# A change to a kernel

A Trainium2 kernel in raw Bass. Each change is traced through the code before it is run; then its result is given, and at the end why.

## The inputs

From the reference program:

~~~python
kernel_name = 'mk_sandwich_d1_jaxref_r4_c8e2fa'
_drawn_inputs = setup_inputs
def setup_inputs(seed: int=0):
    np.random.seed(seed)
    _w = jnp.asarray
    def _L0_attn_setup():
        import jax, jax.numpy as jnp
        import numpy as np
        B, N, D = (2, 512, 256)
        H = 16
        HD = D // H
        ROPE_BASE = 10000.0
        def _rotate_half(t):
            t = t.reshape(*t.shape[:-1], -1, 2)
            x1, x2 = (t[..., 0], t[..., 1])
            return jnp.stack((-x2, x1), axis=-1).reshape(*t.shape[:-2], -1)
        def _apply_rope(t, cos, sin):
            return t * cos + _rotate_half(t) * sin
        key = jax.random.key(seed)
        ks = jax.random.split(key, 5)
        s = 0.02
        return {'x': jax.random.normal(ks[0], (B, N, D), dtype=jnp.float32), 'qkv_w': jax.random.normal(ks[1], (3 * D, D), dtype=jnp.float32) * s, 'qkv_b': jax.random.normal(ks[2], (3 * D,), dtype=jnp.float32) * s, 'proj_w': jax.random.normal(ks[3], (D, D), dtype=jnp.float32) * s, 'proj_b': jax.random.normal(ks[4], (D,), dtype=jnp.float32) * s}
    _L0_attn_in = _L0_attn_setup()
    def _L0_ffn_setup():
        import jax, jax.numpy as jnp
        import numpy as np
        D_MODEL, D_FF, RANK = (256, 1024, 64)
        B, S = (4, 1024)
        key = jax.random.key(seed)
        ks = jax.random.split(key, 7)
        return {'x': jax.random.normal(ks[0], (B, S, D_MODEL), dtype=jnp.float32), 'U1': jax.random.normal(ks[1], (D_MODEL, RANK), dtype=jnp.float32) * 0.02, 'V1': jax.random.normal(ks[2], (RANK, D_FF), dtype=jnp.float32) * 0.02, 'b1': jnp.zeros((D_FF,), dtype=jnp.float32), 'U2': jax.random.normal(ks[3], (D_FF, RANK), dtype=jnp.float32) * 0.02, 'V2': jax.random.normal(ks[4], (RANK, D_MODEL), dtype=jnp.float32) * 0.02, 'b2': jnp.zeros((D_MODEL,), dtype=jnp.float32)}
    _L0_ffn_in = _L0_ffn_setup()
    _d = {'L0_attn_x': _L0_attn_in['x'], 'L0_attn_qkv_w': _L0_attn_in['qkv_w'], 'L0_attn_qkv_b': _L0_attn_in['qkv_b'], 'L0_attn_proj_w': _L0_attn_in['proj_w'], 'L0_attn_proj_b': _L0_attn_in['proj_b'], 'L0_ffn_U1': _L0_ffn_in['U1'], 'L0_ffn_V1': _L0_ffn_in['V1'], 'L0_ffn_b1': _L0_ffn_in['b1'], 'L0_ffn_U2': _L0_ffn_in['U2'], 'L0_ffn_V2': _L0_ffn_in['V2'], 'L0_ffn_b2': _L0_ffn_in['b2']}
    _x0 = _d['L0_attn_x']
    _d['L0_attn_x'] = jax.random.normal(jax.random.fold_in(jax.random.key(seed), 1), (8, 1024, 256), dtype=_x0.dtype)
    del _x0
    return _d
def setup_inputs(seed=0):
    import zlib
    import numpy as np
    out = dict(_drawn_inputs(seed))
    spreads = {'L0_ffn_b1': (0.0, 0.1), 'L0_ffn_b2': (0.0, 0.1)}
    factors = {'L0_ffn_U1': 3.368, 'L0_ffn_V1': 3.797}
    for name, (base, spread) in spreads.items():
        noise = np.random.default_rng([zlib.crc32(name.encode()), seed]).standard_normal(out[name].shape)
        drawn = base * np.exp(spread * noise) if base else spread * noise
        out[name] = jnp.asarray(drawn.astype(out[name].dtype))
    for name, factor in factors.items():
        out[name] = (out[name] * factor).astype(out[name].dtype)
    return out
~~~

## The kernel

This version passes the check below. Parts that the changes do not touch are left out, as marked.

~~~python
import collections
import numpy as np
import concourse.bass as bass
from concourse import mybir
from contextlib import ExitStack
class Waits:
    def __init__(self, engine):
        self.engine, self.known = engine, {}
    def wait_ge(self, sem, value):
        if value > self.known.get(id(sem), 0):
            self.known[id(sem)] = value
            self.engine.wait_ge(sem, value)
NB, NT, D, FF, RK = 8, 1024, 256, 1024, 64
# ... lines 14 to 20 left out
MAXES = [(2, 0), (6, 1), (3, 0), (1, 0), (4, 0), (5, 0), (6, 0), (5, 1), (7, 0), (7, 1), (0, 0), (4, 1)]
FIRST = [(t, 0) for t in range(4)] + [m for m in MAXES if m[0] >= 4]
ROWS, SHIFT = 48, 50
# ... lines 24 to 27 left out
def reach(g, s):
    t, half = (MAXES if g else FIRST)[s]
# ... lines 30 to 33 left out
def open_end(g, s):
    t, half, _, _ = reach(g, s)
# ... lines 36 to 45 left out
def pace(columns):
    work = [[2 * len(u) * n + EACH for u in units(n)] for n in columns]
    total, at, out = sum(map(sum, work)), 0, []
    for w in work:
        out.append([])
        for x in w:
            out[-1].append(EVEN * (at / total * SLOTS) + (1 - EVEN) * (len(out) - 1 + (len(out[-1])) / 2))
            at += x
# ... lines 54 to 71 stand in the diff
        def when(name, n=0, gap=0.5):
            return DUE[name][c] + gap * n
        at += [(when("ln_stats", j), ("ln_stats", b, c, j)) for j in range(4)]
        at += [(when("ln_dev"), (n, b, c)) for n in ("ln_dev", "ln_pow", "ln_shift")]
        at += [(when("ln_rows", j), ("ln_rows", b, c, j)) for j in range(4)]
        at += [(when("xt", k, 1), ("xt", b, c, k)) for k in range(2)]
        for p in range(2):
            at += [(when(f"qk{p}", m, 1), ("qk", b, c, 2 * p + m)) for m in range(2)]
            at += [(when(f"rope{p}", n, 1), ("rope", b, c, p, n)) for n in range(3)]
            at += [(when(f"{n}{p}"), (n, b, c, p)) for n in ("round", "rest", "send")]
# ... lines 82 to 85 left out
    at = [(z + DUE["proj"][c] + q, ("proj", b, c, 2 * q)) for q in range(2)]
# ... lines 87 to 93 left out
    at = [(20.5, ("fold",))]
# ... lines 95 to 123 left out
    return sorted(at, key=lambda a: a[0])
# ... lines 125 to 127 left out
    at = [(358.25, (n,)) for n in ("f_load", "f_zero", "f_fill")] + [(373, ("f_weights",))]
# ... lines 129 to 154 left out
def needs(step):
# ... lines 156 to 158 left out
    if what in ("ln_stats", "ln_dev", "ln_pow", "ln_shift", "ln_rows"):
        b, c = at[:2]
        last = (b, 0) if c else (b - 1, 1)
        return {"ln_stats": [("load_x", b), ("ln_dev", *last)], "ln_dev": [("ln_stats", b, c, 3), ("ln_shift", *last)],
                "ln_pow": [("ln_dev", b, c), ("ln_rows", *last, 3)], "ln_shift": [("ln_pow", b, c), ("ln_rows", *last, 3)],
                "ln_rows": [("ln_shift", b, c), ("xt", *last, 1)]}[what]
    if what == "xt":
        return [("ln_rows", *at[:2], 3)]
    if what == "xt_out":
        return [("xt", *at), ("values", at[0] - 1, 6)]
    if what == "qk":
# ... lines 170 to 176 stand in the diff
    if what == "round":
        return [("rope", *at, 2)]
    if what == "rest":
# ... lines 180 to 188 stand in the diff
        return [("xt_out", b, 1, 1), ("qk", b, 1, 3)]
    if what == "values_out":
# ... lines 191 to 197 stand in the diff
    if what == "max_out":
        return [("max", *at), ("chain_b", at[0] - 2)]
    if what == "chain_a":
# ... lines 201 to 215 left out
    if what in ("select", "product"):
        g, s = at
        last = ("exp", g, s, len(units(width(s)[3])) - 1)
# ... lines 219 to 238 left out
    if what in ("y_stats", "y_dev", "y_pow", "y_shift", "y_rows", "residual", "store"):
# ... lines 240 to 243 left out
    if what in ("fold_out",):
        return [("fold", *at)]
    return forward_needs(what, at)
def forward_needs(what, at):
    last = NB - 1
    if what in ("f_load", "f_zero"):
# ... lines 250 to 309 left out
for engine, names in (
        ("PE", "xt qk values fold max chain_turn score product proj f_turn f_u1 up down f_y"),
# ... lines 312 to 324 stand in the diff
        return rope_by(*at[:3])
    if what == "round":
        return round_by(*at)
    if what in ("f_norm", "f_res"):
        last = at[0] == NB - 1 and at[2] == int(what == "f_norm")
        return {"f_norm": ("ACT", "DVE"), "f_res": ("POOL", "DVE")}[what][last]
# ... lines 331 to 333 left out
COST = {"xt": 440, "qk": 1730, "values": 1730, "fold": 870, "chain_turn": 110, "proj": 1730,
        "f_turn": 440, "f_u1": 1730, "up": 660, "down": 870, "f_y": 870,
        "ln_rows": 500, "xt_out": 500, "qk_out": 590, "values_out": 500, "chain_turn_out": 200, "ot_copy": 500,
        "y_rows": 500, "f_turn_out": 500, "gelu": 600, "q_out": 500,
# ... lines 338 to 344 stand in the diff
LATE = {"PE": 270, "ACT": 160, "DVE": 60, "POOL": 60, "SP": 2500, "send": 4500, "load_group": 4000, "load_x": 9000,
        "att_load": 5000, "store": 6000}
SWITCH, LOAD_ROWS, STAY, SLACK = 200, 100, 1.5, 0
def cost(step):
    what, *at = step
    if what in ("score", "max", "exp", "max_out"):
# ... lines 351 to 353 left out
            return 80 + 830 * 2 * pairs * n // 1000
        if what == "max_out":
# ... lines 356 to 361 stand in the diff
def tiling(step):
    return {"score": "rows", "max": "rows", "up": "rows", "f_y": "rows", "product": "columns", "down": "halves", "f_u1": "halves"}.get(
        step[0], "columns" if step[0] in ("qk", "values", "fold", "proj") else "whole")
def order_of_work():
    due, queues = {}, {}
    for t, step in due_times() + forward_times():
        due[step] = t
        queues.setdefault((taker(step), step[0]), collections.deque()).append(step)
    of = {}
    for engine, name in queues:
# ... lines 372 to 377 left out
    bank, after, holds = {}, {}, {}
    mode = None
# ... lines 380 to 393 left out
        if step[0] in ("score", "max"):
# ... lines 395 to 397 left out
        elif step[0] in ("xt", "qk", "values") and step[1] == 0:
# ... lines 399 to 401 left out
        elif step[0] in TAKEN:
# ... lines 403 to 412 left out
        for engine, heads in of.items():
# ... lines 414 to 434 left out
        (start, _, q, banks), engine = best
        step = q.popleft()
# ... lines 437 to 450 left out
        if step[0] in EMPTIES:
# ... lines 452 to 457 left out
def block_kernel(nc, x, w_qkv, b_qk, b_v, w_proj, b_proj, u1, v1, b1, u2, v2, b2,
# ... lines 459 to 462 left out
    split = nc.dram_tensor("split_parts", (2, 2, 2, 16, 16, NT), fp32, kind="Internal").ap()
    mid = nc.dram_tensor("block_mid", (NB * NT, D), fp32, kind="Internal").ap()
# ... lines 465 to 467 left out
    ORDER, BANK, AFTER = order_of_work()
    NTH = {}
    for steps in ORDER.values():
        counts = {}
        for step in steps:
# ... lines 473 to 479 stand in the diff
        def sem(name):
            return ctx.enter_context(nc.semaphore(name))
        with ExitStack() as mem:
# ... lines 483 to 486 left out
            EO = sb("EO", [128, 4, 512])
            TA = sb("TA", [128, 2, 512])
            TB = sb("TB", [128, 2, 512])
            PARTS = sb("PARTS", [128, 4, 512], fp32r)
            WQ = sb("WQ", [128, 2, 768])
            COS = sb("COS", [128, NT])
            SIN = sb("SIN", [128, NT])
            X = [sb("X0", [128, 8, D]), None, sb("X2", [128, 8, D])]
            QK = [None] * 3
            for i in (2, 0, 1):
                QK[i] = sb(f"QK{i}", [128, 2, 2, NT], fp32r)
            PB = [sb(f"PB{i}", [128, 4, 512]) for i in range(4)]
            VL = [sb(f"VL{i}", [128, 4, 25, 16]) for i in range(2)]
            VU = sb("VU", [128, 4, 25, 16])
            BQ = sb("BQ", [128, 4])
            BQS = sb("BQS", [128, 4])
# ... lines 503 to 509 left out
            RS = sb("RS", [128, 4])
            NM = sb("NM", [128, 4])
# ... lines 512 to 519 left out
            YS = [sb(f"Y{i}", [128, 4, D]) for i in range(2)]
# ... lines 521 to 528 left out
            YRS = [sb(f"YRS{i}", [128, 4]) for i in range(2)]
            YNM = [sb(f"YNM{i}", [128, 4]) for i in range(2)]
# ... lines 531 to 552 left out
        YF = [[sb(f"F_Y{n}{i}", [128, 8] + w) for n, w in (("ST", [6]), ("MV", [2]), ("VE", []), ("RS", []), ("NM", []))]
# ... lines 554 to 558 left out
        RING = ctx.enter_context(nc.psum_tensor("RING", [128, 6, 512], fp32))
        PV = ctx.enter_context(nc.psum_tensor("PV", [128, 512], fp32))
        MI = ctx.enter_context(nc.psum_tensor("MI", [128, 512], fp32))
        BANKS = [MI[:, :]] + [RING[:, i, :] for i in range(6)]
        TP, QP = RING[:, 5, :], RING[:, 4, :]
        GP, YP = [[RING[:, 2 * i + a, :] for a in range(2)] for i in range(2)], [PV, MI]
        s_wt, s_wq, s_tab, s_wp = sem("s_bias_eye"), sem("s_w_qkv"), sem("s_tables"), sem("s_w_proj")
# ... lines 566 to 577 stand in the diff
        o_mi = {n: sem(f"o_{n}") for n in TAKEN}
        r_t, r_r, r_l = ({e: sem(f"{e}_{n}") for e in ("POOL", "DVE")} for n in ("products", "rope", "rest"))
        c_hi = {e: sem(f"{e}_rounded") for e in ("ACT", "DVE")}
        g_ones = sem("g_ones")
        p_max, v_max, v_chain = sem("p_max"), sem("v_max"), sem("v_chain")
        p_score, a_exp, g_sel = sem("p_score"), sem("a_exp"), sem("g_select")
        p_pv, a_ot, v_inv, g_att = sem("p_values_sum"), sem("a_out_copy"), sem("v_inverse"), sem("g_scaled")
        v_yst, v_yag, v_yve, v_ynm = sem("v_y_stats"), sem("v_y_aggregates"), sem("v_y_variance"), sem("v_y_shift")
        g_yrs, a_yn, g_res = sem("g_y_pow"), sem("a_y_norm"), sem("g_residual")
        f_w, f_c, f_v1s = sem("f_weights"), sem("f_consts"), sem("f_v1_parts")
        f_x = [sem(f"f_x{i}") for i in range(5)]
        f_st, f_ag, f_ve, f_nm, f_pow, f_xh = (sem(f"f_{n}") for n in ("stats", "aggregates", "variance", "shift", "pow", "xhat"))
        f_t, f_xt, f_u1, f_hi, f_lo, f_v1, f_g = (sem(f"f_{n}") for n in ("turn", "xt", "u1", "high", "low", "v1", "gelu"))
        f_u2, f_q, f_v2, f_y, f_yst, f_yag = (sem(f"f_{n}") for n in ("u2", "q", "v2", "y", "y_stats", "y_aggregates"))
# ... lines 592 to 597 stand in the diff
            if step[0] == "max":
                return v_max, NTH[("max_out",) + step[1:]]
            if step[0] == "score":
# ... lines 601 to 604 left out
        def rotation(b, c, p):
            ta, tb = TA[:, :, :], TB[:, :, :]
            if rope_by(b, c, p) == "DVE":
                ta, tb = (Y[:, :, :].rearrange("p a d -> p (a d)").rearrange("p (a t) -> p a t", a=2) for Y in YS)
            return ta, tb
        def table(tab, c):
# ... lines 611 to 620 stand in the diff
        SCORED = [sum(len(units(width(i)[3])) for i in range(s + 1)) for s in range(SLOTS)]
        SELECTS = [sum(diagonal(i) for i in range(s + 1)) for s in range(SLOTS)]
        def rotate(e, w, b, c, p, n):
            by = rope_by(b, c, p)
            ta, tb = rotation(b, c, p)
            turn = -(-NTH["rope", b, c, p, n] // 3)
            if n == 0:
# ... lines 628 to 646 stand in the diff
            w = Waits(e)
            e.dma_start(IDF[:, :], eye).then_inc(s_wt, 16)
            e.dma_start(BQ[:, :], b_qk).then_inc(s_wt, 16)
# ... lines 650 to 652 left out
            e.dma_start(COS[:, :], tab_cos).then_inc(s_tab, 16)
            e.dma_start(SIN[:, :], tab_sin).then_inc(s_tab, 16)
# ... lines 655 to 664 left out
            w.wait_ge(v_one, 1)
# ... lines 666 to 673 left out
            for step in ORDER["SP"]:
                what, *at = step
                if what == "load_x":
                    b, = at
                    if b >= 3:
                        w.wait_ge(g_res, NTH["residual", b - 3, 1, 2])
                    e.dma_start(X[b % 3][:, :, :], x_rows[b]).then_inc(s_x[b % 3], 16)
                elif what == "send":
                    b, c, p = at
                    w.wait_ge(r_l[rope_by(b, c, p)], NTH["rest", b, c, p])
                    if b >= 2:
# ... lines 685 to 700 stand in the diff
                        for which, terms in ((0, TERMS_Q), (1, TERMS_K)):
                            for h in range(2):
                                src = split[b % 2, terms[t], which, h0:h0 + 4, :, span].rearrange("(k h) f t -> h f k t", h=2)
                                r0 = 64 * h + 16 * t
                                e.dma_start(QK[g % 3][r0:r0 + 16, which, :, span].bitcast(fp32), src[h]).then_inc(
                                    s_ld0 if c == 0 else s_ld[g % 3], 16)
                elif what == "shift":
# ... lines 708 to 711 left out
                    for s in range(2):
                        for h in range(2):
                            row, r0 = 64 * h + ROWS + s, 32 * s + 16 * h
                            e.dma_start(QK[g % 3][row:row + 1, 0, :, :].bitcast(fp32).rearrange("a k (t p) -> a (k t) p", p=128),
                                        NSROW[g % 2][r0:r0 + 16, :]).then_inc(s_sh[g % 3], 16)
                elif what == "att_load":
# ... lines 718 to 720 left out
                    if g >= 2:
                        w.wait_ge(g_att, NTH["att_scale", (g // 2 - 1) // 2, c, (g // 2 - 1) % 2])
                    if g >= 4:
                        w.wait_ge(p_mi["proj"], NTH["proj", g // 4 - 1, c, 2])
                    w.wait_ge(v_mask, 1)
# ... lines 726 to 729 left out
                elif what == "store":
                    b, c = at
                    w.wait_ge(g_res, NTH["residual", b, c, 2])
                    w.wait_ge(s_mid[c], 16 * b)
                    e.dma_start(mid_rows[2 * b + c], YS[c][:, :, :]).then_inc(s_mid[c], 16)
# ... lines 735 to 742 stand in the diff
                    load_f(0)
                    e.dma_start(FIDF[:, :], eye).then_inc(f_w, 16)
                    e.dma_start(U1[:, :, :], u1.rearrange("(k p) n -> p k n", p=128)).then_inc(f_w, 16)
# ... lines 746 to 761 left out
                elif what == "f_store":
                    i, js, a = at
                    w.wait_ge(f_resv if i == NB - 1 and a == 0 else f_res, NTH["f_res", i, js, a])
                    rows = slice(js[0], js[-1] + 1)
                    e.dma_start(out_rows[2 * i + a][:, rows, :], FY[i % 2][:, a, rows, :]).then_inc(f_o[i % 2], 16)
            w.wait_ge(s_mid[0], 16 * NB)
            w.wait_ge(s_mid[1], 16 * NB)
            for k in range(2):
                w.wait_ge(f_o[k], 16 * sum(s[0] == "f_store" and s[1] % 2 == k for s in ORDER["SP"]))
        def tensor(e):
# ... lines 772 to 779 left out
            for step in ORDER["PE"]:
# ... lines 781 to 817 left out
                elif what == "max":
                    g, s, u = at
                    t, half, k0, n = reach(g, s)
# ... lines 821 to 925 left out
                elif what == "f_y":
# ... lines 927 to 929 left out
                    w.wait_ge(o_mi["proj"], 4 * NB)
# ... lines 931 to 937 left out
        def vector(e):
            w = Waits(e)
            e.memset(HALF[:, :], -0.5).then_inc(v_half, 1)
            e.memset(ROW[:, 0:64], 1.0)
            e.memset(ROW[:, 64:128], 0.0).then_inc(v_one, 1)
# ... lines 943 to 951 stand in the diff
                    b, c, j = at
                    w.wait_ge(*x_there(b, c))
                    w.wait_ge(v_ag, NTH["ln_dev", b, c] - 1)
                    e.bn_stats(ST[:, j, :], X[b % 3][:, 4 * c + j, :]).then_inc(v_st, 1)
                elif what == "ln_dev":
                    b, c = at
                    w.wait_ge(v_st, NTH["ln_stats", b, c, 3])
                    w.wait_ge(g_rs, NTH["ln_dev", b, c] - 1)
                    w.wait_ge(v_nm, NTH["ln_dev", b, c] - 1)
# ... lines 961 to 963 left out
                    w.wait_ge(v_ag, NTH["ln_dev", b, c])
                    e.tensor_scalar(VE[:, :], MV[:, :, 1], EPS, None, ALU.add).then_inc(v_ve, 1)
                elif what == "ln_shift":
                    b, c = at
                    w.wait_ge(g_rs, NTH["ln_dev", b, c])
                    w.wait_ge(a_xh, NTH["ln_rows", b, c, 0] - 1)
                    e.scalar_tensor_tensor(out=NM[:, :], in0=MV[:, :, 0], scalar=-1.0, in1=RS[:, :],
                                           op0=ALU.mult, op1=ALU.mult).then_inc(v_nm, 1)
                elif what == "rope":
                    rotate(e, w, *at)
# ... lines 974 to 980 stand in the diff
                    w.wait_ge(s_mask, 192)
                    stage = ATT[0][:, :, :].rearrange("p a d -> p (a d)")
                    e.tensor_copy(MASKQ[:, :, :], stage[:, 0:256].rearrange("p (z q) -> p z q", z=2))
                    e.tensor_copy(MASKK[:, :, :], stage[:, 256:384].rearrange("p (z q) -> p z q", z=2)).then_inc(v_mask, 1)
                    w.wait_ge(s_wp, 48)
                    e.tensor_copy(BVW[:, :, :], BV[:, :].unsqueeze(2).to_broadcast([128, 2, 128])).then_inc(v_bvw, 1)
                elif what == "fold_out":
                    w.wait_ge(p_mi["fold"], 1)
                    e.tensor_tensor(BP[:, :], MI[:, 0:D], BP[:, :], ALU.add).then_inc(o_mi["fold"], 1)
                elif what == "max_out":
                    g, s, u = at
                    t, half, k0, n = reach(g, s)
# ... lines 993 to 1020 left out
                elif what == "proj_out":
                    b, c, q0 = at
                    w.wait_ge(p_mi["proj"], NTH["proj", b, c, q0])
                    w.wait_ge(o_mi["fold"], 1)
                    w.wait_ge(s_mid[c], 16 * b)
                    e.tensor_tensor(YS[c][:, q0, :], MI[:, 0:256], BP[:, :], ALU.add)
                    e.tensor_tensor(YS[c][:, q0 + 1, :], MI[:, 256:512], BP[:, :], ALU.add).then_inc(o_mi["proj"], 1)
# ... lines 1028 to 1032 left out
                elif what == "y_dev":
# ... lines 1034 to 1041 left out
                    e.tensor_scalar(YVE[c][:, :], YMV[c][:, :, 1], EPS, None, ALU.add).then_inc(v_yve, 1)
                elif what == "y_shift":
# ... lines 1044 to 1046 left out
                        w.wait_ge(a_yn, NTH["y_rows", b - 1, c, 3])
                    e.scalar_tensor_tensor(out=YNM[c][:, :], in0=YMV[c][:, :, 0], scalar=-1.0, in1=YRS[c][:, :],
                                           op0=ALU.mult, op1=ALU.mult).then_inc(v_ynm, 1)
# ... lines 1050 to 1057 stand in the diff
                    e.tensor_copy(V1A[:, :], V1S[:, :]).then_inc(f_v1s, 1)
                    w.wait_ge(f_v1s, 1)
                    e.tensor_tensor(V1B[:, :], V1S[:, :], V1A[:, :].bitcast(fp32), ALU.subtract).then_inc(f_v1s, 1)
                elif what == "f_stats":
# ... lines 1062 to 1073 left out
                    e.tensor_scalar(FVE[:, :], FMV[:, :, 1], EPS, None, ALU.add).then_inc(f_ve, 1)
                elif what == "f_rows":
                    n, = at
                    i, a = divmod(n, 2)
                    w.wait_ge(f_pow, n + 1)
                    e.scalar_tensor_tensor(out=FNM[:, :], in0=FMV[:, :, 0], scalar=-1.0, in1=FRS[:, :],
                                           op0=ALU.mult, op1=ALU.mult).then_inc(f_nm, 1)
# ... lines 1081 to 1108 left out
                elif what == "f_spread":
                    i, js = at
                    YS_, YM, YV, _, _ = YF[i % 2]
# ... lines 1112 to 1118 left out
                    e.tensor_scalar(YV[:, :].rearrange("p (a j) -> p a j", a=2)[:, :, rows],
                                    YM[:, :, :].rearrange("p (a j) s -> p a j s", a=2)[:, :, rows, 1],
                                    EPS, None, ALU.add).then_inc(f_yve, 1)
                elif what == "f_shift":
                    i, js = at
                    _, YM, _, YR, YN = YF[i % 2]
                    rows = slice(js[0], js[-1] + 1)
                    w.wait_ge(f_ypow, NTH["f_spread", i, js])
                    e.scalar_tensor_tensor(
# ... lines 1128 to 1130 left out
                        op0=ALU.mult, op1=ALU.mult).then_inc(f_ynm, 1)
                elif what == "f_norm":
                    i, js, a = at
                    y = FY[i % 2]
                    _, _, _, YR, YN = YF[i % 2]
                    w.wait_ge(f_ynm, NTH["f_spread", i, js])
                    for j in js:
                        r = 4 * a + j
                        ins = e.tensor_scalar(y[:, a, j, :], y[:, a, j, :], YR[:, r:r + 1], YN[:, r:r + 1], ALU.mult, ALU.add)
                    ins.then_inc(f_yn, 1)
                elif what == "f_res":
                    i, js, a = at
                    y = FY[i % 2]
                    rows = slice(js[0], js[-1] + 1)
                    w.wait_ge(f_yna, NTH["f_norm", i, js, a])
# ... lines 1146 to 1152 stand in the diff
                    b, c, j = at
                    w.wait_ge(v_nm, NTH["ln_dev", b, c])
                    w.wait_ge(p_mi["xt"], 2 * (NTH["ln_dev", b, c] - 1))
                    e.activation(XH[:, j, :], X[b % 3][:, 4 * c + j, :], ACT.Identity,
                                 scale=RS[:, j:j + 1], bias=NM[:, j:j + 1]).then_inc(a_xh, 1)
                elif what == "xt_out":
                    b, c, k = at
                    w.wait_ge(p_mi["xt"], NTH["xt", b, c, k])
                    w.wait_ge(p_mi["values"], 4 * b)
                    e.activation(XT[:, k, 512 * c:512 * c + 512], BANKS[BANK["xt", b, c, k][0]][:, :], ACT.Copy).then_inc(o_mi["xt"], 1)
# ... lines 1163 to 1175 stand in the diff
                    if j0 >= 4 or b >= 2:
                        w.wait_ge(p_pv, PER * (b if j0 >= 4 else b - 1))
                    v = values(b, j0)[:, j0 % 4:j0 % 4 + 2, 0:24, :].rearrange("p j (i n) d -> p j i n d", n=3)
                    e.activation(v[:, :, :, 1:3, :].rearrange("p j i n d -> p j i (n d)"),
                                 BANKS[BANK["values", b, j0][0]][:, :].rearrange("p (j i d) -> p j i d", j=2, i=8),
                                 ACT.Copy).then_inc(o_mi["values"], 1)
                elif what == "chain_turn_out":
# ... lines 1183 to 1186 left out
                    e.activation(NSROW[g % 2][:, :], MI[0:64, 0:128], ACT.Copy).then_inc(o_mi["chain_turn"], 1)
                elif what == "exp":
                    g, s, u = at
                    c, j, off, n = width(s)
# ... lines 1191 to 1196 stand in the diff
                    g, c = at
                    w.wait_ge(p_pv, SLOTS * g + (4 if c == 0 else 12))
                    w.wait_ge(s_att[1 - c], 80 * (g + c))
                    e.activation(OT[:, :], PV[:, :], ACT.Copy).then_inc(a_ot, 1)
                elif what == "y_rows":
                    b, c, j = at
                    w.wait_ge(v_ynm, NTH["y_dev", b, c])
                    e.activation(YS[c][:, j, :], YS[c][:, j, :], ACT.Identity,
                                 scale=YRS[c][:, j:j + 1], bias=YNM[c][:, j:j + 1]).then_inc(a_yn, 1)
                elif what == "f_turn_out":
# ... lines 1207 to 1209 left out
                    e.activation(FXT[n % 2][:, k, :], TP[:, :], ACT.Copy).then_inc(f_xt, 1)
                elif what == "gelu":
# ... lines 1212 to 1217 left out
                    e.activation(H[i % 2][:, a, f, :], GP[(NTH["up", i, f] - 1) % 2][a], ACT.Gelu_apprx_tanh,
                                 bias=B1[:, f:f + 1]).then_inc(f_g, 1)
                elif what == "q_out":
# ... lines 1221 to 1224 left out
                    e.activation(FQ[i % 2][:, :], QP[:, :], ACT.Copy).then_inc(f_q, 1)
                elif what == "f_norm":
# ... lines 1227 to 1229 left out
                    for j in js:
                        r = 4 * a + j
                        ins = e.activation(y[:, a, j, :], y[:, a, j, :], ACT.Identity,
                                           scale=YF[i % 2][3][:, r:r + 1], bias=YF[i % 2][4][:, r:r + 1])
# ... lines 1234 to 1247 stand in the diff
                    e.tensor_tensor(RS[:, :], VE[:, :], HALF[:, :], ALU.pow).then_inc(g_rs, 1)
                elif what == "rope":
                    rotate(e, w, *at)
                elif what == "rest":
                    rest_of(e, w, *at)
                elif what == "select":
                    g, s = at
                    buf = PB[(SLOTS * g + s) % 4]
# ... lines 1256 to 1258 left out
                elif what == "att_scale":
                    b, c, k = at
                    w.wait_ge(v_inv, NTH["att_inverse", b, c, k])
                    e.tensor_tensor(ATT[c][:, k, :], ATT[c][:, k, :], SUM[c][:, :], ALU.mult).then_inc(g_att, 1)
# ... lines 1263 to 1268 left out
                elif what == "residual":
                    b, c, j0 = at
                    w.wait_ge(a_yn, NTH["y_rows", b, c, 3])
                    e.tensor_tensor(YS[c][:, j0:j0 + 2, :], YS[c][:, j0:j0 + 2, :], X[b % 3][:, 4 * c + j0:4 * c + j0 + 2, :],
                                    ALU.add).then_inc(g_res, 1)
# ... lines 1274 to 1279 left out
                elif what == "f_ypow":
                    i, js = at
                    rows = slice(js[0], js[-1] + 1)
                    _, _, YV, YR, _ = YF[i % 2]
# ... lines 1284 to 1299 left out
def kernel(**inputs):
# ... lines 1301 to 1307 left out
    w, bias = a["L0_attn_qkv_w"], a["L0_attn_qkv_b"]
# ... lines 1309 to 1333 left out
    for name, v in given.items():
        v = np.ascontiguousarray(v)
        arrays[name] = v
        args.append(nc.dram_tensor(name, v.shape, mybir.dt.from_np(v.dtype), kind="ExternalInput").ap())
# ... lines 1338 to 1341 left out
~~~

## The check

Each version is built for the chip and then run in the instruction-level simulator with its race detector on. The run must end, and the outputs must be finite and agree with the reference within bounds. A version can fail by a data race, a semaphore race, a deadlock, NaN or inf, wrong values, a read of memory that it has not written, or a refusal by the build. The simulator fills memory that was never written with NaN and refuses most reads of bytes that still belong to an earlier tile. The race detector takes semaphore waits and drains, with what follows from them, as order. Queue order serves between TensorE's matmuls and transposes, except in the row-tile case below; on another engine it does not order a compute instruction's write after an earlier compute instruction's read, whatever the distance. It also counts as data races, when nothing orders them, two engines on one PSUM bank and 32-partition quadrant, reads included; two matmuls from different row tiles of one tiling mode into one bank and quadrant; and two Pool instructions in which different Q7 cores both read or both write the same 16 partitions, the cores being counted from each operand's start partition. A wait on an engine's compute instruction covers its earlier compute instructions. Most reads of SBUF or PSUM bytes last written under another tensor's name are refused, padding included.

## Change 1, to the kernel above

~~~diff
--- before.py
+++ after.py
@@ -54,18 +54,17 @@
     return out
 def prep_times(b):
     if b == 0:
-        steps = [("ln_stats", 0, 0, j) for j in range(4)] + [("ln_dev", 0, 0), ("ln_pow", 0, 0), ("ln_shift", 0, 0)]
-        steps += [("ln_rows", 0, 0, j) for j in range(4)] + [("xt", 0, 0, 0), ("xt", 0, 0, 1)]
-        steps += [("ln_stats", 0, 1, j) for j in range(4)] + [("ln_dev", 0, 1), ("ln_pow", 0, 1), ("ln_shift", 0, 1), ("qk", 0, 0, 2)]
-        steps += [("ln_rows", 0, 1, j) for j in range(4)] + [("qk", 0, 0, 3), ("qk", 0, 0, 0)]
-        steps += [("rope", 0, 0, 1, n) for n in range(3)] + [("qk", 0, 0, 1), ("xt", 0, 1, 0)]
-        steps += [("rope", 0, 0, 0, n) for n in range(3)] + [("xt", 0, 1, 1)]
-        steps += [(n, 0, 0, p) for p in (1, 0) for n in ("round", "rest", "send")] + [("load_group", 0, 0)]
-        steps += [("qk", 0, 1, 0), ("qk", 0, 1, 1), ("values", 0, 0), ("qk", 0, 1, 2), ("qk", 0, 1, 3)]
-        steps += [("rope", 0, 1, 0, n) for n in range(3)] + [("values", 0, 2)]
-        steps += [("rope", 0, 1, 1, n) for n in range(3)] + [(n, 0, 1, 1) for n in ("round", "rest", "send")]
-        steps += [("values", 0, 4)] + [(n, 0, 1, 0) for n in ("round", "rest", "send")] + [("values", 0, 6), ("load_group", 0, 1)]
-        steps.append(("fold_weights",))
+        steps = []
+        for c in range(2):
+            steps += [("ln_stats", 0, c, j) for j in range(4)] + [("ln_dev", 0, c), ("ln_pow", 0, c), ("ln_shift", 0, c)]
+            steps += [("ln_rows", 0, c, j) for j in range(4)] + [("xt", 0, c, 0), ("xt", 0, c, 1)]
+        steps += [("qk", 0, c, m) for c in range(2) for m in (2, 3, 0, 1)] + [("ones", 1), ("ones", 2)]
+        for c in range(2):
+            steps += [("rope", 0, c, p, n) for p in (1, 0) for n in range(3)] + [("round", 0, c, p) for p in (1, 0)]
+            steps += [(n, 0, c, p) for p in (1, 0) for n in ("rest", "send")] + [("load_group", 0, c)]
+            if c == 0:
+                steps.append(("fold_weights",))
+        steps += [("values", 0, j) for j in (0, 2, 4, 6)]
         return [(-1000 + i, s) for i, s in enumerate(steps)]
     at = []
     for c in range(2):
@@ -170,7 +169,7 @@
         return [("xt_out", at[0], at[1], 1)]
     if what == "qk_out":
         b, c, m = at
-        return [("qk", *at)] + [("send", *last, m // 2) for last in [(b, 0) if c else (b - 1, 1)]]
+        return [("qk", *at)] + ([("send", *last, m // 2) for last in [(b, 0) if c else (b - 1, 1)]] if (b, c) != (0, 1) else [])
     if what == "rope":
         b, c, p, n = at
         return [("qk_out", b, c, 2 * p + 1), ("qk_out", b, c, 2 * p)] if n == 0 else [("rope", b, c, p, n - 1)]
@@ -180,9 +179,11 @@
         return [("round", *at)]
     if what == "send":
         return [("rest", *at), ("load_group", 4 * (at[0] - 2) + 3, None)]
+    if what == "ones":
+        return [("ln_pow", 0, 1)]
     if what == "load_group":
         g, c = at
-        return [("send", g // 4, i, p) for i in (range(2) if c is None else (c,)) for p in range(2)] + [
+        return [("ones", g)] + [("send", g // 4, i, p) for i in (range(2) if c is None else (c,)) for p in range(2)] + [
             ("score", g - 3, SLOTS - 1, len(units(width(SLOTS - 1)[3])) - 1)]
     if what == "values":
         b, j0 = at
@@ -191,7 +192,7 @@
         b, j0 = at
         return [("values", b, j0), ("product", 4 * b - (1 if j0 >= 4 else 5), SLOTS - 1)]
     if what in ("fold", "fold_weights"):
-        return [("fold_weights",)] if what == "fold" else []
+        return [("fold_weights",)] if what == "fold" else [("rest", 0, 0, 0)]
     if what == "max":
         g, s, u = at
         return [("load_group", g, None)] if g else [("load_group", 0, 0), ("load_group", 0, 1 if FIRST[s][0] >= 4 else 0)]
@@ -312,13 +313,13 @@
         ("ACT", "ln_rows xt_out qk_out values_out chain_turn_out exp ot_copy y_rows f_turn_out gelu q_out"),
         ("DVE", "ln_stats ln_dev ln_shift max_out chain_a chain_b att_inverse proj_out fold_weights fold_out y_stats y_dev"
                 " y_shift f_zero f_weights f_stats f_rows f_u1_out f_y_out f_spread f_shift"),
-        ("POOL", "ln_pow select att_scale y_pow residual f_pow f_ypow"),
+        ("POOL", "ones ln_pow select att_scale y_pow residual f_pow f_ypow"),
         ("SP", "load_x send load_group shift att_load store f_load f_fill f_rest f_next f_store")):
     TAKER.update(dict.fromkeys(names.split(), engine))
 def rope_by(b, c, p):
-    return "DVE" if b == 0 and c == p else "POOL"
+    return "DVE" if b == 0 else "POOL"
 def round_by(b, c, p):
-    return "ACT" if b == 0 and c != p else "DVE"
+    return "ACT" if b == 0 else "DVE"
 def taker(step):
     what, *at = step
     if what in ("rope", "rest"):
@@ -338,7 +339,7 @@
         "ln_stats": 420, "ln_dev": 850, "ln_shift": 160, "chain_a": 420, "chain_b": 200, "proj_out": 840,
         "fold_weights": 900, "fold_out": 420, "y_stats": 420, "y_dev": 850, "y_shift": 400, "f_zero": 600, "f_weights": 2600,
         "f_stats": 2500, "f_rows": 1900, "f_u1_out": 1400, "f_y_out": 1530, "f_spread": 850, "f_shift": 170,
-        "ln_pow": 1100, "select": 640, "y_pow": 1100, "residual": 1300, "f_pow": 1100, "f_ypow": 1050,
+        "ones": 3700, "ln_pow": 1100, "select": 640, "y_pow": 1100, "residual": 1300, "f_pow": 1100, "f_ypow": 1050,
         "rope": 2400, "round": 750, "rest": 2360, "att_scale": 1300, "att_inverse": 650, "f_norm": 1000, "f_res": 1250,
         "load_x": 600, "send": 3300, "load_group": 5600, "shift": 2500, "store": 500, "att_load": 3000, "f_load": 5000, "f_fill": 3000,
         "f_rest": 2400, "f_next": 1200, "f_store": 600}
@@ -356,6 +357,10 @@
             return 150 + 1050 * 2 * pairs * n // 1000
         masked = what == "max" and open_end(*at[:2])
         return pairs * (10 * n // 24 + 15 + 170 * masked)
+    if what in ("rope", "rest") and at[0] == 0:
+        return 1400 if what == "rope" else 1250
+    if what == "round" and at[0] == 0:
+        return 1060
     if what == "product":
         return 40 * width(at[1])[3] // 24 + 25
     return COST[what]
@@ -473,7 +478,7 @@
             counts[step[0]] = NTH[step] = counts.get(step[0], 0) + 1
     SENT, sent = {}, [0, 0]
     for what, *at in ORDER["SP"]:
-        if what == "send":
+        if what == "send" and tuple(at[:2]) != (0, 1):
             sent[at[2]] += 1
             SENT[tuple(at)] = sent[at[2]]
     with ExitStack() as ctx:
@@ -566,12 +571,14 @@
         s_x0, s_mask = sem("s_x_first"), sem("s_mask")
         s_x = [sem(f"s_x{i}") for i in range(3)]
         s_out = [sem(f"s_parts{i}") for i in range(2)]
+        s_first = [sem(f"s_first{i}") for i in range(2)]
         s_ld0 = sem("s_load_first")
         s_ld = [sem(f"s_load{i}") for i in range(3)]
         s_sh = [sem(f"s_shift{i}") for i in range(3)]
         s_mid = [sem(f"s_mid{i}") for i in range(2)]
         s_att = [sem(f"s_att{c}") for c in range(2)]
-        v_half, v_one, v_pv0, v_cst, v_bvw, v_mask = (sem(f"v_{n}") for n in ("half", "row", "pv_zero", "consts", "bias_wide", "mask"))
+        v_half, v_one, v_pv0, v_bvw, v_mask = (sem(f"v_{n}") for n in ("half", "row", "pv_zero", "bias_wide", "mask"))
+        a_cst = sem("a_consts")
         v_st, v_ag, v_ve, v_nm = sem("v_stats"), sem("v_aggregates"), sem("v_variance"), sem("v_shift")
         g_rs, a_xh = sem("g_pow"), sem("a_xhat")
         p_mi = {n: sem(f"p_{n}") for n in TAKEN}
@@ -592,6 +599,8 @@
         f_yve, f_ypow, f_ynm, f_yn, f_yna = (sem(f"f_{n}") for n in ("y_variance", "y_pow", "y_shift", "y_norm", "y_norm_act"))
         f_res, f_resv = sem("f_residual"), sem("f_residual_vector")
         f_o = [sem(f"f_out{i}") for i in range(2)]
+        def parts_sent(b, c, p):
+            return (s_first[p], 64) if (b, c) == (0, 1) else (s_out[p], 64 * SENT[b, c, p])
         def x_there(b, c):
             return (s_x0, 16) if (b, c) == (0, 0) else (s_x[b % 3], 16 * (b // 3 + 1))
         def out_of(step):
@@ -611,10 +620,14 @@
             return tab[:, 512 * c:512 * c + 512].unsqueeze(1).to_broadcast([128, 2, 512])
         def values(b, j):
             return VU if j >= 4 else VL[b % 2]
-        def pair(p):
-            return EO[:, 2 * p:2 * p + 2, :]
-        def rounded(p):
-            return PARTS[:, 2 * p:2 * p + 2, :]
+        def fine(b, c):
+            return PB[0] if (b, c) == (0, 1) else EO
+        def coarse(b, c):
+            return PB[1][:, :, :].bitcast(fp32r) if (b, c) == (0, 1) else PARTS[:, :, :]
+        def pair(b, c, p):
+            return fine(b, c)[:, 2 * p:2 * p + 2, :]
+        def rounded(b, c, p):
+            return coarse(b, c)[:, 2 * p:2 * p + 2, :]
         def ring(step, pairs, n):
             first = BANK[step][0] - 1
             return RING[:, first:first + 2, 0:len(pairs) * n].rearrange("p h (k n) -> p h k n", n=n)
@@ -628,19 +641,20 @@
                 w.wait_ge(o_mi["qk"], max(NTH["qk_out", b, c, 2 * p], NTH["qk_out", b, c, 2 * p + 1]))
                 w.wait_ge(s_tab, 32)
                 w.wait_ge(r_r[by], turn - 1)
-                e.tensor_tensor(ta, pair(p), table(COS, c), ALU.mult)
+                e.tensor_tensor(ta, pair(b, c, p), table(COS, c), ALU.mult)
             elif n == 1:
-                e.tensor_tensor(tb, pair(p), table(SIN, c), ALU.mult).then_inc(r_t[by], 1)
+                e.tensor_tensor(tb, pair(b, c, p), table(SIN, c), ALU.mult).then_inc(r_t[by], 1)
             else:
                 w.wait_ge(r_t[by], turn)
-                e.tensor_tensor(EO[:, 2 * p, :], ta[:, 0, :], tb[:, 1, :], ALU.subtract)
-                e.tensor_tensor(EO[:, 2 * p + 1, :], ta[:, 1, :], tb[:, 0, :], ALU.add).then_inc(r_r[by], 1)
+                e.tensor_tensor(fine(b, c)[:, 2 * p, :], ta[:, 0, :], tb[:, 1, :], ALU.subtract)
+                e.tensor_tensor(fine(b, c)[:, 2 * p + 1, :], ta[:, 1, :], tb[:, 0, :], ALU.add).then_inc(r_r[by], 1)
         def rest_of(e, w, b, c, p):
             w.wait_ge(c_hi[round_by(b, c, p)], NTH["round", b, c, p])
-            e.tensor_tensor(pair(p), pair(p), rounded(p).bitcast(fp32), ALU.subtract).then_inc(r_l[rope_by(b, c, p)], 1)
+            e.tensor_tensor(pair(b, c, p), pair(b, c, p), rounded(b, c, p).bitcast(fp32), ALU.subtract).then_inc(r_l[rope_by(b, c, p)], 1)
         def round_waits(w, b, c, p):
             w.wait_ge(r_r[rope_by(b, c, p)], NTH["rope", b, c, p, 2] // 3)
-            w.wait_ge(s_out[p], 64 * (SENT[b, c, p] - 1))
+            if (b, c) != (0, 1):
+                w.wait_ge(s_out[p], 64 * (SENT[b, c, p] - 1))
         def mid_done(i):
             return 16 * (i + 1)
         def sync(e):
@@ -685,16 +699,17 @@
                         w.wait_ge(*loaded(4 * (b - 2) + 3))
                     for a in range(2):
                         m = 2 * p + a
-                        for s, src in enumerate((PARTS[:, m, :].bitcast(fp32), EO[:, m, :])):
+                        for s, src in enumerate((coarse(b, c)[:, m, :].bitcast(fp32), fine(b, c)[:, m, :])):
                             dst = split[b % 2, s, p, :, 8 * a:8 * a + 8, 512 * c:512 * c + 512]
-                            e.dma_start(dst.rearrange("h f t -> h f t"), src).then_inc(s_out[p], 16)
+                            e.dma_start(dst.rearrange("h f t -> h f t"), src).then_inc(parts_sent(b, c, p)[0], 16)
                 elif what == "load_group":
                     g, c = at
                     b, h0 = g // 4, 4 * (g % 4)
                     span = slice(0, NT) if c is None else slice(512 * c, 512 * c + 512)
                     for p in range(2):
-                        w.wait_ge(s_out[p], 64 * max(SENT[b, i, p] for i in (range(2) if c is None else (c,))))
-                    w.wait_ge(g_ones, 6)
+                        for i in range(2) if c is None else (c,):
+                            w.wait_ge(*parts_sent(b, i, p))
+                    w.wait_ge(g_ones, 2 * min(g, 2) + 2)
                     if g >= 3:
                         w.wait_ge(p_score, UNITS * (g - 2))
                     for t in range(3):
@@ -735,8 +750,8 @@
                 elif what == "f_load":
                     w.wait_ge(o_mi["values"], 4 * NB)
                     w.wait_ge(p_score, UNITS * (NG - 2))
-                    w.wait_ge(s_out[0], 64 * 2 * NB)
-                    w.wait_ge(s_out[1], 64 * 2 * NB)
+                    w.wait_ge(s_out[0], 64 * (2 * NB - 1))
+                    w.wait_ge(s_out[1], 64 * (2 * NB - 1))
                     w.wait_ge(g_res, NTH["residual", NB - 2, 1, 2])
                     for a in range(2):
                         e.dma_start(V1S[64 * a:64 * a + 64, :], v1).then_inc(f_w, 16)
@@ -943,9 +958,6 @@
             for v in (*VL, VU):
                 e.memset(v[:, :, 0:25:3, :], 1.0)
             e.memset(PV[:, :], 0.0).then_inc(v_pv0, 1)
-            w.wait_ge(s_wt, 32)
-            e.tensor_scalar(BQS[:, 0:2], BQ[:, 0:2], 0.25, None, ALU.mult)
-            e.tensor_copy(BQS[:, 2:4], BQ[:, 2:4]).then_inc(v_cst, 1)
             for step in ORDER["DVE"]:
                 what, *at = step
                 if what == "ln_stats":
@@ -974,7 +986,7 @@
                 elif what == "round":
                     b, c, p = at
                     round_waits(w, b, c, p)
-                    e.tensor_copy(rounded(p), pair(p)).then_inc(c_hi["DVE"], 1)
+                    e.tensor_copy(rounded(b, c, p), pair(b, c, p)).then_inc(c_hi["DVE"], 1)
                 elif what == "rest":
                     rest_of(e, w, *at)
                 elif what == "fold_weights":
@@ -1050,8 +1062,8 @@
                 elif what == "f_zero":
                     w.wait_ge(o_mi["qk"], 8 * NB)
                     w.wait_ge(r_l["POOL"], max(NTH["rest", NB - 1, c, p] for c in range(2) for p in range(2)))
-                    w.wait_ge(s_out[0], 64 * 2 * NB)
-                    w.wait_ge(s_out[1], 64 * 2 * NB)
+                    w.wait_ge(s_out[0], 64 * (2 * NB - 1))
+                    w.wait_ge(s_out[1], 64 * (2 * NB - 1))
                     e.memset(FHALF[:, :], -0.5).then_inc(f_c, 1)
                 elif what == "f_weights":
                     w.wait_ge(f_w, 144)
@@ -1146,7 +1158,10 @@
                     e.tensor_tensor(y[:, a, rows, :], y[:, a, rows, :], X1[i % 5][:, a, rows, :], ALU.add).then_inc(f_resv, 1)
         def scalar(e):
             w = Waits(e)
-            w.wait_ge(v_cst, 1)
+            w.wait_ge(s_wt, 32)
+            e.activation(BQS[:, 0:2], BQ[:, 0:2], ACT.Copy, scale=0.25)
+            e.activation(BQS[:, 2:4], BQ[:, 2:4], ACT.Copy).then_inc(a_cst, 1)
+            w.wait_ge(a_cst, 1)
             for step in ORDER["ACT"]:
                 what, *at = step
                 if what == "ln_rows":
@@ -1163,13 +1178,14 @@
                 elif what == "qk_out":
                     b, c, m = at
                     w.wait_ge(p_mi["qk"], NTH["qk", b, c, m])
-                    w.wait_ge(s_out[m // 2], 64 * (SENT[b, c, m // 2] - 1))
-                    e.activation(EO[:, m, :], BANKS[BANK["qk", b, c, m][0]][:, :], ACT.Identity, bias=BQS[:, m:m + 1],
+                    if (b, c) != (0, 1):
+                        w.wait_ge(s_out[m // 2], 64 * (SENT[b, c, m // 2] - 1))
+                    e.activation(fine(b, c)[:, m, :], BANKS[BANK["qk", b, c, m][0]][:, :], ACT.Identity, bias=BQS[:, m:m + 1],
                                  scale=0.25 if m < 2 else 1.0).then_inc(o_mi["qk"], 1)
                 elif what == "round":
                     b, c, p = at
                     round_waits(w, b, c, p)
-                    e.activation(rounded(p), pair(p), ACT.Copy).then_inc(c_hi["ACT"], 1)
+                    e.activation(rounded(b, c, p), pair(b, c, p), ACT.Copy).then_inc(c_hi["ACT"], 1)
                 elif what == "values_out":
                     b, j0 = at
                     w.wait_ge(p_mi["values"], NTH["values", b, j0])
@@ -1191,6 +1207,9 @@
                     pairs = units(n)[u]
                     buf = PB[(SLOTS * g + s) % 4][:, :, 0:n].rearrange("p (k h) n -> p h k n", h=2)
                     w.wait_ge(p_score, NTH["score", g, s, u])
+                    if g == 0:
+                        for p in range(2):
+                            w.wait_ge(*parts_sent(0, 1, p))
                     w.wait_ge(p_pv, SLOTS * g + s - 3)
                     e.activation(buf[:, :, pairs[0]:pairs[-1] + 1, :], ring(("score", g, s, u), pairs, n), ACT.Exp).then_inc(a_exp, 1)
                 elif what == "ot_copy":
@@ -1234,14 +1253,18 @@
                     ins.then_inc(f_yna, 1)
         def gpsimd(e):
             w = Waits(e)
-            for i, q in enumerate(QK):
+            def ones(i):
                 for h in range(2):
-                    e.memset(q[64 * h + 32:64 * h + 64, 1, :, :].bitcast(fp32), 1.0).then_inc(g_ones, 1)
+                    e.memset(QK[i][64 * h + 32:64 * h + 64, 1, :, :].bitcast(fp32), 1.0).then_inc(g_ones, 1)
                     w.wait_ge(g_ones, 2 * i + h + 1)
+            ones(0)
             w.wait_ge(v_half, 1)
             for step in ORDER["POOL"]:
                 what, *at = step
-                if what == "ln_pow":
+                if what == "ones":
+                    w.wait_ge(g_rs, sum(s[0] == "ln_pow" for s in ORDER["POOL"][:ORDER["POOL"].index(step)]))
+                    ones(*at)
+                elif what == "ln_pow":
                     b, c = at
                     w.wait_ge(v_ve, NTH["ln_dev", b, c])
                     w.wait_ge(a_xh, 4 * (NTH["ln_dev", b, c] - 1))
~~~

### Trace

1. The diff in order.
- `prep_times(0)`: new order for batch 0, with new steps `("ones", 1)` and `("ones", 2)`.
- `needs`: `qk_out` (0,1) drops its need of a send; `ones` needs `ln_pow` (0,1); `load_group` needs `ones`; `fold_weights` needs `rest` (0,0,0).
- Takers and costs: batch 0 `rope`/`rest` go to DVE, `round` to ACT, `ones` to POOL.
- `SENT` skips (0,1); new semaphores `s_first[0..1]`; `parts_sent` picks between them.
- `fine`/`coarse`: chunk (0,1) lives in `PB[0]` and `PB[1]` instead of `EO` and `PARTS`.
- Waits on `s_out` skipped for (0,1); the final totals become `64 * (2 * NB - 1)`.
- `BQS` moves from DVE (`v_cst`) to ACT (`a_cst`).
- `exp` of group 0 waits on `parts_sent(0, 1, p)`.
- `g_ones`: two increments at the start, four later; `load_group` waits `2 * min(g, 2) + 2`.

2. Send counts. Each `send` issues 2 x 2 DMAs of 16, so 64 per (b,c,p). `s_first[p]` receives only (0,1): 64, matching its wait. On `s_out[p]`, (0,0) is 1, (1,0) is 2, (1,1) is 3, and (7,1) is 15. The final wait of 64 * 15 = 960 equals 2*8-1 sends. Can a wait for 64 be met by increments of (1,0)? The `send` of (1,0,p) follows `rest`, which follows `round`, and `round_waits` holds for `s_out[p] >= 64 * (2 - 1)`. So no second send is in flight before the first has landed. That also shows why (0,1), no longer held behind (0,0), needs its own semaphore.

3. `EO` and `PARTS` at (1,0). `qk_out` waits `s_out[m // 2] >= 64`, the send of (0,0), and the last user of `EO` before it is (0,0), since (0,1) went to `PB`. That DMA followed `rest`, which followed `round` through `c_hi`, which followed `rope` through `r_r`. All earlier DVE and ACT accesses are behind the wait. `round` (1,0) on DVE waits the same value before it writes `PARTS`.

4. `PB[0]` and `PB[1]` within chunk (0,1).
- ACT `qk_out` writes `PB[0][:, m, :]`, and `rope` n=0 waits `o_mi["qk"]`.
- n=2 overwrites after `r_t >= turn`, which covers the reads of n=0 and n=1.
- ACT `round` writes `PB[1]` after `r_r`; DVE `rest` rewrites `PB[0]` after `c_hi["ACT"]`; the DMA waits `r_l["DVE"]`.
- Shapes agree: `PB` is [128, 4, 512] like `EO`, and the bitcast between two 4-byte types keeps them.
- No printed line touches `PB` earlier. Any staging there in omitted lines is not visible.

5. Does `exp` overwrite `PB` while the DMA reads it? Group 0 slot 0 writes `PB[0]`, slot 1 `PB[1]`. The added lines wait `s_first[0] >= 64` and `s_first[1] >= 64` first. The Trainium skill's DMA page says that only the full count means that all data landed, and 64 is the full sum of four DMAs. Through the DMA's `r_l` wait, the ACT reads in `round` and the DVE writes in `rest` are covered as well. From slot 4 on, the existing `p_pv` wait applies.

6. Can that wait hang ACT? `exp` follows `score`. The group's maxima include tiles with t >= 4, whose `max` needs `("load_group", 0, 1)`, and that needs both sends of (0,1). The row shift loaded for the group comes from those maxima. So the rounds and `qk_out` of (0,1) precede `exp` in a schedule that respects these needs. The exact needs of `score` are in omitted lines.

7. DVE temporaries. All four batch 0 rotations use `YS` as `ta`/`tb`. The rope queue is one deque, so steps run in threes: `NTH` 1..12 gives turns 1, 2, 3, 4. n=0 waits `r_r >= turn - 1`, which covers the reads of the preceding n=2. `proj_out` later writes `YS` behind a `proj` that depends on the whole chain through loads and scores. POOL's first rope is (1,0), with `turn` 1. The `r_r`, `r_l` and `c_hi` counts come from per-engine `NTH`, so they follow the new takers.

8. `ones`. `ones(0)` gives 1, 2; `ones(1)` waits 3, 4 after its memsets; `ones(2)` waits 5, 6. `load_group` 0 waits 2, 1 waits 4, 2 and later wait 6. The rows matter: the memset covers 32..63 and 96..127 of `which` 1, and the load's t=2 overwrites 32..47 and 96..111, so the load must be second, and it is.
   The Pool hazard: a memset starting at partition 32 puts cores 0 and 1 on partitions that `ln_pow` serves with cores 2 and 3. Before `ones`, `w.wait_ge(g_rs, ...)` counts every `ln_pow` ahead of it in the queue; after each memset there is a wait on itself. Could a different Pool step come first? Batch 1 ropes lie far behind a step ready right after `ln_pow` (0,1). The Trainium skill's GPSIMD page asks for a semaphore wait where a Pool instruction reads partitions that a different core wrote in the preceding one.

9. `("ones", 0)` and `("ones", 3)` never exist as steps. `needs` already names absent steps, such as `("score", -3, ...)` for group 0 and `("send", -1, 1, ...)`, so absent entries must be tolerated by the order builder.

10. `BQS`. ACT waits `s_wt >= 32` as DVE did, writes two disjoint column ranges and waits `a_cst` before reading. The dropped `v_cst` wait also ordered DVE's memsets of `VL`, `VU` and `PV` ahead of ACT, and through ACT ahead of PE. Is that lost? ACT's first `ln_rows` waits `v_nm`, an increment on a compute instruction after those memsets in the DVE program, and a wait on a compute instruction covers earlier compute instructions of that engine. The order returns before any `values_out`.

11. `fold_weights` gives `v_mask`. A hang would need `max_out`, or another step that waits for PE work behind the first `max`, ahead of it on DVE. It becomes ready with `rest` (0,0,0), while the first `max` still needs that chunk's send (3300 plus 4500) and load (5600 plus 4000). Its due place precedes the ropes of c=1, so it falls into that gap. Those ropes need the `qk` of (0,1), ready on PE long before.

12. The riskiest new access is the `PB[0]`/`PB[1]` reuse by `exp`, closed by `w.wait_ge(*parts_sent(0, 1, p))`. Next is the moved memset, closed by the `g_rs` and `g_ones` waits. No printed line leaves an access unordered or a count unreachable. The remaining risk sits in omitted lines that might use `PB`, `v_cst` or the old totals, so the forecast is a pass.

Verdict before the run: it passes the check (chance of passing: 82 in 100).

### Result

The version passed the check.

## Why change 1 passed

A near version failed with a data race:

~~~text
RaceCondition: Serialization hazard (Pool instruction with Q7 core 2 writing SBUF partitions 32-47 then Pool instruction with Q7 core 0 writing SBUF partitions 32-47): the earlier instruction is Pool instruction #9 and engine Pool is only synchronized with Pool instructions through #8 when the current instruction issues; two Q7 cores both reading, or both writing, the same 16 SBUF partitions at the same time can corrupt data and hang the Pool engine (seen on trn2 hardware). Make the Pool engine wait for the earlier instruction's completion before it issues the current one.
Earlier instruction:
[cut]
~~~

From that version to this one (the hunks that bear on the fault; 8 others are left out):

~~~diff
--- before.py
+++ after.py
@@ -1259,4 +1263,5 @@
                 what, *at = step
                 if what == "ones":
+                    w.wait_ge(g_rs, sum(s[0] == "ln_pow" for s in ORDER["POOL"][:ORDER["POOL"].index(step)]))
                     ones(*at)
                 elif what == "ln_pow":
~~~

The weak place is `ones`, moved into POOL's queue behind the `ln_pow` steps. Its memset `QK[i][64 * h + 32:64 * h + 64, ...]` starts at partition 32, so core 0 writes 32-47; `ln_pow` writes `RS[:, :]` from partition 0, where core 2 writes 32-47. Batch 0 has two `ln_pow` steps, and `ones` needs `("ln_pow", 0, 1)`, so by due order both stand ahead (the order builder is left out).

The near version lacks `w.wait_ge(g_rs, sum(s[0] == "ln_pow" ...))` before `ones(*at)`. Its message gives core 2, then core 0, both writing 32-47, with Pool synchronized only through #8 and #9 unfinished; likely the second `ln_pow`, then the first memset of `ones(1)`. The added line then waits for 2 `g_rs` increments.

The rule is the message's and the check's: two cores both reading, or both writing, the same 16 partitions need a wait for the earlier instruction's completion or an explicit drain. The GPSIMD skill page agrees that consecutive Pool instructions are no barrier between cores. In the earlier passing kernel all six memsets preceded any `ln_pow`, each followed by a wait on `g_ones`. That wait still stands inside `ones`, so it protects what follows. Eight other hunks also differ between the two versions and are not printed; the message names only the Pool instructions.

On a chip. No chip run of this version is shown, and a pass in the simulator leaves that open.

The trace in hindsight. Step 8 decided it: it named the core overlap and the `g_rs` wait that the near version lacked; step 12 ranked this second, after the `PB` reuse. Recounted: `g_ones` 2, 4, 6; 15 sends on each `s_out`, 960; DVE turns 1 to 4; `g_rs` 2. Step 8's claim that no other Pool step comes first, step 11's "falls into that gap", and step 9's absent needs rest on the left-out order builder; step 6's needs of `score` and step 4's earlier uses of `PB` rest on left-out lines too. The pass settles these for the simulator. What the eight left-out hunks change was not run by itself.

To carry over. When a Pool memset that starts off partition 0 is moved behind other Pool work, check by start partition which 16-partition blocks different Q7 cores would both read or both write in it and in any earlier Pool instruction, and that POOL first waits for that instruction's completion, by a wait that covers it or an explicit drain.
